# A change to a kernel

A Trainium2 kernel in raw Bass. Each change is traced through the code before it is run; then its result is given, and at the end why.

## The kernel

This version passes the check below. Parts that the changes do not touch are left out, as marked.

~~~python
from contextlib import ExitStack
import concourse.bass as bass
from concourse import mybir
ALU = mybir.AluOpType
ACT = mybir.ActivationFunctionType
AX = mybir.AxisListType
F32 = mybir.dt.float32
F16 = mybir.dt.float16
I32 = mybir.dt.int32
P = 128
HI, LO = 0, 1
PASSES = ((HI, HI), (LO, HI), (HI, LO))
# ... lines 13 to 22 left out
def build_program(nc, cond_gt, cond_er, xT, x, wc, mask, bias0, router, w0, wbase, bias1, lora_a, lora_b,
                  gate, w1, out):
    _, KT, N = xT.shape
    D = KT * P
    B = cond_er.shape[1]
    GH, _, TQ = wc.shape[1:4]
    Q = P // TQ
    E = gate.shape[2]
    S = N // B
    NT = N // P
    TPB = S // P
# ... lines 34 to 38 left out
    FS = [min(P, F - P * f) for f in range(FT)]
    SHARED = NEXP - E
    FLAT = NEXP * WE
    NP = NT
    PIECE = FLAT // NP
    SHARES = 8
    K_TOP = 2
    TILES = (N * K_TOP + E * (P - 1)) // P
    PAD = E // 2
    LOOPS = (TILES - 5) // 2
    TWO = NT // 2
    SF = SHARED * F
    REST = SF % P
    ST = SF // P + 1
    SR = [P] * (ST - 1) + [REST]
    DOWN_PASSES = [((HI, HI), (LO, HI), (HI, LO))] * (ST - 1) + [((HI, HI), (HI, LO))]
    EARLY = 3 * ST + 3
    DOWN = {EARLY + 1: 2}
    WARM = 8
    SCALED = {EARLY + 1: (0, 1), B * ST - 1: (2, 3)}
    ROW = 2 * D
    DUMMY = 2 * P
    ENTRIES = K_TOP * NT
    ND = B // 2
    NTD = ND * TPB
    NTR = NT - NTD
    TWO_D = NTD // 2
    DENSE = slice(0, NTD)
    SORTED = slice(NTD, NT)
    TILES0 = (NTR * P * K_TOP + E * (P - 1)) // P
    BURST = 4
# ... lines 70 to 82 stand in the diff
    slot_rows = nc.dram_tensor("slot_rows", (TILES0 * P, ROW), F16).ap()
    slot_out = nc.dram_tensor("slot_out", (TILES0 * P, D), F32).ap()
    with ExitStack() as ctx:
        def sb(name, shape, dt, where=ctx):
            return where.enter_context(nc.sbuf_tensor(name, shape, dt))
        def sem(name):
            return ctx.enter_context(nc.semaphore(name))
        def flat(ap):
            return ap.rearrange("p a b -> p (a b)")
        xrow = sb("xrow", [P, NT, ROW], F16)
        hs = sb("hs", [P, 2, KT, N], F16)
        x1 = sb("x1", [P, NT, D], F32)
        w1s = sb("w1s", [P, 2, FLAT], F16)
        wls = sb("wls", [P, B, 2, KT, D], F16)
# ... lines 97 to 103 left out
        ident16 = sb("ident16", [P, P], F16)
        before = sb("before", [P, P], F16)
# ... lines 106 to 120 left out
        t1 = sb("t1", [P, NT, E], F32)
        t2 = sb("t2", [P, NT, E], F32)
        lg = sb("lg", [P, NT, E], F32)
        ex = sb("ex", [P, NT, E], F32)
        oh1 = sb("oh1", [P, NT, E], F32)
        oh2 = sb("oh2", [P, NT, E], F32)
        coef = sb("coef", [P, NT, E], F32)
        sel16 = sb("sel16", [P, 2 * NT, E], F16)
        st = sb("st", [P, 9, NT], F32)
        M1, K1, M2, SUM, S2, REC, BIAS, W1, W2 = (st[:, i, :] for i in range(9))
        cnt = sb("cnt", [P, E], I32)
        scan = sb("scan", [P, 2, PAD + E], F32)
        base = sb("base", [P, E], F32)
        idx = sb("idx", [P, 2, NT], I32)
        tef = sb("tef", [1, TILES], F32)
        te = sb("te", [1, TILES], I32)
# ... lines 137 to 143 stand in the diff
        xs = xrow[:].rearrange("p t (a k n) -> p t a k n", a=2, k=KT)
        l0 = ExitStack()
        w0_raw = sb("w0_raw", [P, PAIRS, KT, PW], F32, l0)
        first = ExitStack()
        mask_in = sb("mask_in", [P, KT * D], F32, first)
        stack = sb("stack", [P, Q], F32, first)
        mix = sb("mix", [P, GH * B, Q], F32, first)
        warm = sb("warm", [P, 512], F16, first)
        wacc = sb("wacc", [P, B, KT * D], F32, first)
        first.close()
        second = ExitStack()
        piece = sb("piece", [P, 2, PIECE], F32, second)
        la = sb("la", [P, D], F32, second)
        lb = sb("lb", [P, D], F32, second)
# ... lines 158 to 160 left out
        zrow = sb("zrow", [P, ROW], F16, second)
        second.close()
        l0.close()
        sil = sb("sil", [P, 2, S], F32)
        prod = sb("prod", [P, 2, S], F32)
        yg0 = sb("yg0", [P, K_TOP, TPB, D], F32)
        rows = sb("rows", [P, 2, ROW], F16)
        rT = sb("rT", [P, 2, 2, KT, P], F16)
        ract = sb("ract", [P, 2, 2, F], F16)
        aT = sb("aT", [P, 2, FT, 2, P], F16)
        yb = sb("yb", [P, 2, D], F32)
        acts = sb("acts", [P, 2, ST, 2, S], F16)
        hot_lo = yg0[:].rearrange("p k t d -> p (k t d)").bitcast(F16).rearrange("p (n m) -> p n m", n=ENTRIES)
        hot_hi = wls[:].rearrange("p b a k d -> p (b a k d)")[:, 0:ENTRIES * 2 * TILES].rearrange(
            "p (n a i) -> p n a i", n=ENTRIES, a=2)
        wc_in = x1[:].rearrange("p a b -> p (a b)").rearrange("p (h k q w) -> p h k q w", h=GH, k=KT, q=TQ)
        w0_in = [w0_raw[:, j] for j in range(PAIRS)]
# ... lines 178 to 187 stand in the diff
        bank = [ctx.enter_context(nc.psum_tensor(f"bank{i}", [P, 512], F32)) for i in range(8)]
        bank16 = [b[:].bitcast(F16) for b in bank]
        rank0 = bank[4][:, D:D + NTR * E + E]
        rank1 = bank[6][:, D:D + NT * E + E]
        slot_sums = bank[7][:, D + NT * E:D + NT * E + 2 * TILES]
        names = (
            "s_y",
            "s_mask",
            "s_small",
            "s_lw",
            "s_tok",
            "s_const",
            "s_pool",
# ... lines 201 to 222 left out
            "s_rt0",
            "s_rows0",
# ... lines 225 to 230 left out
            "s_cmb0",
# ... lines 232 to 279 left out
        sm = {n: sem(n) for n in names}
# ... lines 281 to 284 left out
        s_piece = [sem(f"s_piece{c}") for c in range(NP)]
        s_row = [sem(f"s_row{c}") for c in range(2)]
        s_load0 = [sem(f"s_load0{c}") for c in range(DEEP)]
        s_kept0 = [sem(f"s_kept0{c}") for c in range(DEEP)]
        s_top = [sem(f"s_top{c}") for c in range(NTR)]
# ... lines 290 to 292 left out
        PARTS = [slice(0, TPB), slice(TPB, NT)]
        ALL = slice(0, NT)
        block = ctx.enter_context(nc.Block())
        def w_gu(hl, k, g, f):
            full = SF - REST
            o = k * 2 * SF + (g * full + f * P if f < ST - 1 else 2 * full)
            return w1s[:, hl, o:o + (P if f < ST - 1 else 2 * REST)]
        def w_dn(hl, f):
            o = KT * 2 * SF + f * D
            return w1s[:, hl, o:o + D]
# ... lines 303 to 310 left out
        def gate_logits(layer, tiles):
            o = tiles.start * E + (D if layer and tiles.start >= NTD else 0)
            return bank[6 + layer][:, o:o + (tiles.stop - tiles.start) * E]
        def burst(i):
            u = i - BURST_AT
            return range(u * BURST, min((u + 1) * BURST, TILES0)) if 0 <= u < BURSTS else ()
        def turned_rows(i):
            u = burst(i)
            return [t for t in ((*range(2),) if i == BURST_AT else ()) + tuple(s + 2 for s in u) if t < TILES0]
# ... lines 320 to 335 left out
        def _(sp):
            sp.dma_start(ycol[:], cond_gt).then_inc(sm["s_y"], 16)
            for k in range(KT):
                for h in range(GH):
                    sp.dma_start(wc_in[:, h, k], wc[:, h, k]).then_inc(s_wc[h * KT + k], 16)
            sp.dma_start(mask_in[:], mask).then_inc(sm["s_mask"], 16)
            def load_x(c):
                sp.dma_start(x_in[c], xT[:, :, c * S:(c + 1) * S]).then_inc(s_xin[c], 16)
            def load_w0(j):
                sp.dma_start(w0_in[j], w0[:, :, j * PW:(j + 1) * PW]).then_inc(s_w0in[j], 16)
# ... lines 346 to 351 left out
            sp.wait_ge(sm["s_mixed"], B)
            sp.dma_start(x1[:, 0:TPB], x[:, 0:TPB]).then_inc(s_x1[0], 16)
            load_w0(2)
            load_w0(3)
            sp.dma_start(x1[:, TPB:NT], x[:, TPB:NT]).then_inc(s_x1[1], 16)
            sp.wait_ge(sm["s_h"], B * KT)
            sp.wait_ge(sm["s_const"], 1)
            sp.dma_start(la[:], lora_a).then_inc(sm["s_lw"], 16)
            sp.dma_start(lb[:], lora_b).then_inc(sm["s_lw"], 16)
            sp.dma_start(wb_in[:], wbase).then_inc(sm["s_lw"], 16)
            def keep(c):
                sp.wait_ge(sm["s_rows"], (c + 1) * TPB)
                sp.dma_start(token_store[c * S:(c + 1) * S, :].rearrange("(t p) w -> p t w", p=P),
                             xrow[:, c * TPB:(c + 1) * TPB]).then_inc(sm["s_tok"], 16)
# ... lines 366 to 373 stand in the diff
                sp.dma_start(rows0[i % DEEP], slot_rows[i * P:(i + 1) * P, :]).then_inc(s_load0[i % DEEP], 16)
            def keep_out0(i):
                sp.wait_ge(sm["s_y0"], i + 1)
                sp.dma_start(slot_out[i * P:(i + 1) * P, :], yb0[i % DEEP]).then_inc(s_kept0[i % DEEP], 16)
# ... lines 378 to 384 stand in the diff
                if n == 2:
                    clear(TILES0 // 2, TILES0)
            keep(0)
# ... lines 388 to 406 stand in the diff
            for c in range(B):
                for k in range(K_TOP):
                    at = DUMMY + k * N + c * S
                    sp.dma_start(yg[c][:, k], results[at:at + S, :].rearrange("(t p) d -> p t d", p=P)
                                 ).then_inc(s_yg[c], 16)
            for t in range(0, NT, 2):
                sp.wait_ge(sm["s_acc"], t + 2)
                sp.wait_ge(sm["s_cmb"], t + 2)
                sp.dma_start(out[:, t:t + 2], x1[:, t:t + 2]).then_inc(sm["s_out"], 16)
            sp.wait_ge(sm["s_out"], 16 * TWO)
        @block.gpsimd
        def _(pool):
            done = [0]
# ... lines 420 to 433 left out
                           allow_small_or_imprecise_dtypes=True)
            nc.gpsimd.iota(dummy[:, TILES - 1:TILES], [[0, 1]], base=(TILES - 1) % 2 * P, channel_multiplier=1,
                           allow_small_or_imprecise_dtypes=True)
            nc.gpsimd.iota(rank_e[:], [[-1, E]], base=E, channel_multiplier=0, allow_small_or_imprecise_dtypes=True)
            nc.gpsimd.iota(tile_no[:], [[1, TILES], [0, E]], base=0, channel_multiplier=0,
                           allow_small_or_imprecise_dtypes=True)
            nc.gpsimd.memset(scan[:], 0.0)
            nc.gpsimd.memset(sel16[:], 0.0)
            nc.gpsimd.memset(zrow[:], 0.0)
            link(nc.gpsimd.memset(ones16[:], 1.0))
            nc.gpsimd.affine_select(out=ident16[:], in_=ones16[:], compare_op=ALU.is_equal, fill=0.0, base=0,
                                    pattern=[[-1, P]], channel_multiplier=1)
            nc.gpsimd.affine_select(out=before[:], in_=ones16[:], compare_op=ALU.is_gt, fill=0.0, base=0,
# ... lines 447 to 453 stand in the diff
                if share == SHARES - 1:
                    ins.then_inc(sm["s_pclo"], 1)
            def low_parts(n):
# ... lines 457 to 468 stand in the diff
                low_parts(n)
            pool.wait_ge(sm["s_slots0"], 1)
            pool.wait_ge(sm["s_zero"], 16 * 2)
            for t in range(NTR):
                for k in range(K_TOP):
# ... lines 474 to 489 stand in the diff
            pool.wait_ge(sm["s_rowid"], 1)
            def fetch(i):
                if i >= 2:
                    pool.wait_ge(sm["s_ra"], i - 1)
                pool.indirect_dma_start(rows[:, i % 2], None, token_store,
                                        bass.IndirectOffsetOnAxis(row_in[:, i:i + 1], 0)).then_inc(s_row[i % 2], 16)
            def put(i):
                pool.wait_ge(sm["s_ry"], i + 1)
                pool.indirect_dma_start(results, bass.IndirectOffsetOnAxis(row_out[:, i:i + 1], 0),
                                        yb[:, i % 2], None).then_inc(s_put[i % 2], 16)
            for s in range(-4, TILES + 1):
                if known(s + 4):
                    fetch(s + 4)
                if known(s - 1):
                    put(s - 1)
            for t in range(NT):
# ... lines 506 to 509 left out
                nc.gpsimd.tensor_tensor(x1[:, t], x1[:, t], yg[c][:, 0, q], ALU.add).then_inc(sm["s_add1"], 1)
        @block.scalar
        def _(act):
            def h_hi(layer, c):
                act.wait_ge(sm["s_bsc"], 1)
                for o in range(KT):
                    i = layer * B * KT + c * KT + o
                    act.wait_ge(sm["s_h"], i + 1)
                    nc.scalar.activation(hs[:, HI, o, c * S:(c + 1) * S], h_bank(i)[:], ACT.Identity,
                                         bias=b_sc[:, layer, o:o + 1]).then_inc(sm["s_hhi"], 1)
            def w0_hi(j):
                act.wait_ge(s_w0in[j], 16)
                nc.scalar.activation(w0s[:, HI, :, j * PW:(j + 1) * PW], w0_in[j], ACT.Copy,
# ... lines 523 to 532 left out
            nc.scalar.activation(rs[:, :, HI], rin[:], ACT.Copy, scale=SW).then_inc(sm["s_rsp"], 1)
# ... lines 534 to 541 left out
            w0_hi(1)
            h_hi(0, 3)
            w0_hi(2)
            w0_hi(3)
            act.wait_ge(s_x1[0], 16)
            def add_bias(t):
                nc.scalar.activation(x1[:, t], x1[:, t], ACT.Identity, bias=BIAS[:, t:t + 1]).then_inc(sm["s_bias"], 1)
            def tr_hi(m):
                act.wait_ge(sm["s_tr"], m + 1)
                nc.scalar.activation(xs[:, 2 * m:2 * m + 2, HI], turned(m), ACT.Copy, scale=SX).then_inc(sm["s_trhi"], 1)
            def copy_rows(c, tiles=(0, TPB - 1)):
                for t in range(c * TPB + tiles[0], c * TPB + tiles[1] + 1):
                    act.wait_ge(sm["s_rt"], t + 1)
                    nc.scalar.activation(xrow[:, t], bank16[4 + t % 2][:, 0:2 * D],
# ... lines 556 to 566 stand in the diff
                nc.scalar.activation(piece[:, n % 2], piece[:, n % 2], ACT.Copy, scale=SW).then_inc(sm["s_pcsc"], 1)
# ... lines 568 to 578 stand in the diff
                    act.wait_ge(s_kept0[i % DEEP], 16 * (i // DEEP))
                nc.scalar.activation(yb0[i % DEEP], bank[6 + i % 2][:, D:2 * D], ACT.Copy).then_inc(sm["s_y0"], 1)
            def wl_hi(b):
                act.wait_ge(sm["s_wlf"], b + 1)
                nc.scalar.activation(flat(wls[:, b, HI]), wl[:, b % 2], ACT.Copy).then_inc(sm["s_wlhi"], 1)
            for m in range(TWO_D):
                if m == 1:
                    exps(1, PARTS[1], 1.0 / (SH0 * SW))
                if m == 3:
                    h_hi(1, 0)
                split_piece(2 * m)
                if m >= 1:
                    tr_hi(m - 1)
                wl_hi(m)
                if m == 0:
                    act.wait_ge(sm["s_comb"], 2 * E)
                    act.wait_ge(sm["s_r0"], 1)
# ... lines 596 to 612 stand in the diff
            def shared_act(i):
                c, f, p = i // ST, i % ST, side(i)
                M = SR[f]
                gate = bank[2 * p][0:P] if f < ST - 1 else bank[2 * p][REST:2 * REST]
                if i == 0:
                    tr_hi(TWO_D - 1)
                act.wait_ge(sm["s_gu"], i + 1)
                if i >= 2:
                    act.wait_ge(sm["s_prod"], i - 1)
                nc.scalar.activation(sil[0:M, p], gate, ACT.Silu, scale=1.0 / (SH1 * SW)).then_inc(sm["s_sil"], 1)
                if i == 1:
                    h_hi(1, 1)
                if i == 8:
                    copy_rows(1, (0, 1))
                if i == 9:
                    copy_rows(1, (2, 3))
                for t in burst(i)[:1]:
                    out0(t)
                act.wait_ge(sm["s_prod"], i + 1)
                if f == 0 and c >= 2:
                    act.wait_ge(sm["s_dn"], (c - 1) * TPB)
                nc.scalar.activation(acts[0:M, c % 2, f, HI], prod[0:M, p], ACT.Copy).then_inc(sm["s_ahi"], 1)
                for t in burst(i)[1:]:
# ... lines 636 to 666 stand in the diff
                i, q = s + 1, 1 - par
                if known(i):
                    act.wait_ge(sm["s_rg"], i + 1)
                    if again(i):
                        act.wait_ge(sm["s_rprod"], i - 1)
                    nc.scalar.activation(sil[:, q, 0:F], bank[2 * q][:, 0:F], ACT.Silu,
                                         scale=1.0 / (SH1 * SW)).then_inc(sm["s_rsil"], 1)
                    act.wait_ge(sm["s_rprod"], i + 1)
                    if again(i):
                        act.wait_ge(sm["s_rc"], i - 1)
                    nc.scalar.activation(ract[:, q, HI], prod[:, q, 0:F], ACT.Copy).then_inc(sm["s_rhi"], 1)
                i = s - 1
                if known(i):
# ... lines 680 to 682 left out
                    nc.scalar.activation(yb[:, q], bank[6 + q][:, 0:D], ACT.Copy).then_inc(sm["s_ry"], 1)
# ... lines 684 to 686 left out
            for i in range(EARLY, B * ST):
                shared_act(i)
                for c in SCALED.get(i, ()):
                    act.wait_ge(s_yg[c], 16 * K_TOP)
                    act.wait_ge(sm["s_w1"], 1)
                    for t in range(c * TPB, (c + 1) * TPB):
                        y = yg[c][:, 0, t % TPB]
                        nc.scalar.activation(y, y, ACT.Copy, scale=W1[:, t:t + 1]).then_inc(sm["s_scaled"], 1)
        @block.vector
        def _(dve):
# ... lines 697 to 701 left out
            def h_lo(layer, c):
                for o in range(KT):
                    i = layer * B * KT + c * KT + o
                    dve.wait_ge(sm["s_hhi"], i + 1)
                    nc.vector.scalar_tensor_tensor(hs[:, LO, o, c * S:(c + 1) * S], h_bank(i)[:],
                                                   b_sc[:, layer, o:o + 1], hs[:, HI, o, c * S:(c + 1) * S],
# ... lines 708 to 712 left out
            def w0_lo(j):
                dve.wait_ge(sm["s_w0hi"], j + 1)
                cols = slice(j * PW, (j + 1) * PW)
                nc.vector.scalar_tensor_tensor(w0s[:, LO, :, cols], w0_in[j], SW, w0s[:, HI, :, cols],
# ... lines 717 to 731 left out
            nc.vector.scalar_tensor_tensor(rs[:, :, LO].rearrange("p a k e -> p a (k e)"),
                                           rin[:].rearrange("p a k e -> p a (k e)"), SW,
                                           rs[:, :, HI].rearrange("p a k e -> p a (k e)"),
# ... lines 735 to 740 left out
            def per_expert(a):
                return a.unsqueeze(1).to_broadcast([P, NT, E])
# ... lines 743 to 758 left out
            def selected(tiles, s):
                n = NT + (tiles.start if s == "s_sel" else 0)
                nc.vector.tensor_copy(sel16[:, n:n + tiles.stop - tiles.start], t1[:, tiles]).then_inc(sm[s], 1)
            def shares0(part, tiles):
                dve.wait_ge(sm["s_exp"], part + 1)
# ... lines 764 to 776 left out
            def take_logits(layer, part, tiles):
                dve.wait_ge(sm["s_log"], 4 + part if layer else 2 * part + 1)
                at = gate_logits(layer, tiles).rearrange("p (t e) -> p t e", e=E)
                ins = nc.vector.tensor_copy(lg[:, tiles], at)
                ins.then_inc(sm["s_lg"], 1)
                dve.wait_ge(sm["s_lg"], 2 * layer + part + 1)
# ... lines 783 to 791 left out
            def tr_lo(m):
                dve.wait_ge(sm["s_trhi"], m + 1)
                nc.vector.scalar_tensor_tensor(xs[:, 2 * m:2 * m + 2, LO], turned(m), SX, xs[:, 2 * m:2 * m + 2, HI],
# ... lines 795 to 806 left out
            def wl_lo(b):
                dve.wait_ge(sm["s_wlhi"], b + 1)
                nc.vector.tensor_tensor(flat(wls[:, b, LO]), wl[:, b % 2], flat(wls[:, b, HI]),
# ... lines 810 to 840 left out
            def slots0():
                slot_numbers(rank0[:, 0:NTR * E], SORTED)
# ... lines 843 to 848 left out
            def tile_experts0():
                over = prod[0:1, 0, 0:TILES0 * E].rearrange("p (t e) -> p t e", e=E)
                link(nc.vector.tensor_tensor(over, tile_no[:, 0:TILES0],
                                             scan[0:1, 1, PAD:].unsqueeze(1).to_broadcast([1, TILES0, E]), ALU.is_ge))
                link(nc.vector.tensor_reduce(tef[:, 0:TILES0], over, AX.X, ALU.add))
                nc.vector.tensor_scalar(te0[:], tef[:, 0:TILES0], float(E - 1), float(D), ALU.min,
                                        ALU.mult).then_inc(sm["s_idx0"], 1)
            def operand0(i):
                dve.wait_ge(sm["s_t0"], i + 1)
                if i >= 2:
                    dve.wait_ge(sm["s_m0"], i - 1)
                nc.vector.tensor_copy(rT0[:, i % 2].rearrange("p a k n -> p (a k n)").bitcast(F32),
                                      bank[4 + i % 2][:, D:2 * D]).then_inc(sm["s_x0"], 1)
            def combine0(t):
                for k in range(K_TOP):
                    for a in range(2):
                        r = t - NTD + a
                        if k == 0:
                            dve.wait_ge(s_top[r], 16 * K_TOP)
# ... lines 868 to 874 stand in the diff
                slot_numbers(rank1[:, 0:NT * E], ALL)
                link(nc.vector.tensor_copy(idx[:], st[:, 7:9]))
                link(nc.vector.tensor_scalar(idx[:], idx[:], 7, None, ALU.arith_shift_right))
                link(nc.vector.tensor_copy(slot_hi[:], idx[:].rearrange("p k t -> p (k t)")))
                nc.vector.scalar_tensor_tensor(slot_lo[:], slot_hi[:], -float(P),
                                               st[:, 7:9].rearrange("p k t -> p (k t)"),
                                               ALU.mult, ALU.add).then_inc(sm["s_slots"], 1)
                dve.wait_ge(sm["s_slots"], 1)
            def hot_lanes(k):
                for n in range(k * ENTRIES // TPB, (k + 1) * ENTRIES // TPB):
                    nc.vector.tensor_scalar(hot_lo[:, n], lane16[:], slot_lo[:, n:n + 1], None, ALU.is_equal)
            def hot_tiles(step):
                shape = [P, ENTRIES, TILES]
# ... lines 888 to 896 left out
            def slot_tokens():
# ... lines 898 to 904 left out
                link(nc.vector.tensor_scalar(aux_f[:], inv[:, 1], NT + 1.5, -float(N), ALU.is_gt, ALU.mult))
# ... lines 906 to 917 left out
            def combine(t):
                c, q = t // TPB, t % TPB
                dve.wait_ge(sm["s_add1"], t + 1)
                nc.vector.scalar_tensor_tensor(x1[:, t], yg[c][:, 1, q], W2[:, t:t + 1], x1[:, t],
                                               ALU.mult, ALU.add).then_inc(sm["s_cmb"], 1)
            def shared_dve(i):
# ... lines 924 to 941 left out
                low = acts[:, c % 2, f, LO] if f < ST - 1 else acts[REST:2 * REST, c % 2, f, HI]
                nc.vector.tensor_tensor(low, prod[0:M, p], acts[0:M, c % 2, f, HI],
# ... lines 944 to 946 left out
            def accumulate(c, tiles=(), quarters=range(TPB)):
                if c == B - 1:
                    dve.wait_ge(sm["s_cmb"], NT)
                for q in quarters:
                    t = c * TPB + q
                    dve.wait_ge(sm["s_dn"], t + 1)
                    nc.vector.scalar_tensor_tensor(x1[:, t], bank[4 + q][:, 0:D], 1.0 / (SA * SW), x1[:, t],
# ... lines 954 to 958 left out
            for m in range(TWO_D):
# ... lines 960 to 963 left out
                for j in range(PAIRS):
                    n = 2 * (m * PAIRS + j)
                    for h in range(2):
                        e = 2 * j + h
                        for a in range(2):
# ... lines 969 to 973 left out
                            nc.vector.scalar_tensor_tensor(x1[:, t], bank[(n + a) % 4][:, h * D:(h + 1) * D],
                                                           coef[:, t, e:e + 1], x1[:, t], ALU.mult,
# ... lines 976 to 983 left out
                    if m == 2 and j == 0:
                        dve.wait_ge(sm["s_rank0"], 1)
                        groups(rank0[:, NTR * E:])
# ... lines 987 to 1005 left out
            for i in range(EARLY):
                shared_dve(i)
                if i == 9:
                    dve.wait_ge(sm["s_m0"], TILES0)
# ... lines 1010 to 1033 left out
                if i == 14:
                    dve.wait_ge(sm["s_rank"], 1)
                    groups(rank1[:, NT * E:])
# ... lines 1037 to 1047 left out
            def step(s, par):
# ... lines 1049 to 1066 left out
                if known(i):
# ... lines 1068 to 1072 left out
                    nc.vector.tensor_tensor(ract[:, q, LO], prod[:, q, 0:F], ract[:, q, HI],
# ... lines 1074 to 1078 left out
            for i in range(EARLY, B * ST):
# ... lines 1080 to 1083 left out
                elif TPB <= t < 2 * TPB:
# ... lines 1085 to 1087 left out
            for t in range(t, NT):
# ... lines 1089 to 1091 left out
        def _(pe):
            def group(out_ap, terms, s=None):
                for i, (l, r) in enumerate(terms):
                    mm = nc.tensor.matmul(out_ap, l, r, start=(i == 0), stop=(i == len(terms) - 1))
                if s is not None:
                    mm.then_inc(sm[s], 1)
                return mm
# ... lines 1099 to 1102 left out
            for k in range(KT):
                for h in range(GH):
                    pe.wait_ge(s_wc[h * KT + k], 16)
                    for b in range(B):
                        for q in range(TQ):
                            mm = nc.tensor.matmul(bank[b][q * Q:(q + 1) * Q, k * D:(k + 1) * D], mix[:, h * B + b],
                                                  wc_in[:, h, k, q], start=(h == 0), stop=(h == GH - 1))
                        if h == GH - 1 and k == KT - 1:
                            mm.then_inc(sm["s_mixed"], 1)
# ... lines 1112 to 1125 left out
            def logits(layer, c):
                pe.wait_ge(sm["s_hlo"], (layer * B + c + 1) * KT)
                for t in range(c * TPB, (c + 1) * TPB):
                    mm = group(gate_logits(layer, slice(t, t + 1)),
                               [(hs[:, a, k, t * P:(t + 1) * P], rs[:, layer, b, k, :])
                                for k in range(KT) for a, b in PASSES])
                if c % 2 == 1 or (layer == 0 and c == 0):
                    mm.then_inc(sm["s_log"], 1)
# ... lines 1134 to 1141 left out
            def lora(b):
# ... lines 1143 to 1145 left out
                for k in range(KT):
                    mm = nc.tensor.matmul(bank[7][:, k * D:(k + 1) * D], la[:, k * P:(k + 1) * P], lbw[:, b % 2],
                                          start=True, stop=True)
                mm.then_inc(sm["s_lora"], 1)
            def transposes(m):
                if m < TWO_D:
                    pe.wait_ge(sm["s_comb"], (m + 1) * 2 * E)
                else:
                    pe.wait_ge(sm["s_cmb0"], (m - TWO_D + 1) * 2 * K_TOP)
                    pe.wait_ge(sm["s_prod"], ND * ST - 1 + (m - TWO_D) // 2)
                if m == 0:
                    pe.wait_ge(sm["s_bias"], 2)
                    pe.wait_ge(sm["s_lg"], 2)
                elif m < TWO_D:
                    pe.wait_ge(sm["s_trlo"], m)
                for a in range(2):
# ... lines 1162 to 1178 stand in the diff
                nc.tensor.matmul(out_ap[:, 0:n * E], before[:], sel[:, NT * E:(NT + n) * E], start=True, stop=False)
                for d in range(1, n):
                    nc.tensor.matmul(out_ap[:, 0:n * E], ones16[:], sel[:, (NT - d) * E:(NT + n - d) * E],
                                     start=False, stop=(d == n - 1))
                for t in range(NT, NT + n):
                    mm = nc.tensor.matmul(out_ap[:, n * E:n * E + E], ones16[:], sel[:, t * E:(t + 1) * E],
                                          start=(t == NT), stop=(t == NT + n - 1))
                mm.then_inc(sm[s], 1)
            def token_rows(c, tiles):
                for t in range(c * TPB + tiles[0], c * TPB + tiles[1] + 1):
                    if t >= 2:
                        pe.wait_ge(sm["s_rows"], t - 1)
                    for a in range(2):
                        for k in range(KT):
                            o = (a * KT + k) * P
                            mm = nc.tensor.transpose(bank16[4 + t % 2][:, o:o + P], hs[:, a, k, t * P:(t + 1) * P],
                                                     ident16[:])
                    mm.then_inc(sm["s_rt"], 1)
            def layer1_input(c):
                pe.wait_ge(sm["s_trlo"], (c + 1) * TPB // 2)
# ... lines 1199 to 1205 stand in the diff
                    pe.wait_ge(sm["s_acc"], (c - ND) * TPB + KT)
                project1(c)
            for m in range(TWO_D):
                for j in range(PAIRS):
                    if m == 0:
                        pe.wait_ge(sm["s_w0lo"], j + 1)
                        if j < 2:
                            pe.wait_ge(sm["s_hlo"], (j + 2) * KT)
                    for a in range(2):
                        n = 2 * (m * PAIRS + j) + a
                        if n >= 4:
                            pe.wait_ge(sm["s_comb"], 2 * (n - a - 4) + 3 + a)
                        t = 2 * m + a
                        group(bank[n % 4][:], [(hs[:, x, k, t * P:(t + 1) * P], w0s[:, y, k, j * PW:(j + 1) * PW])
                                               for k in range(KT) for x, y in PASSES], "s_ffn")
                    if j == (m == 0):
                        lora(m)
                    if m == 0 and j == 1:
# ... lines 1224 to 1233 stand in the diff
                            layer1_input(0)
                        if j == 2:
                            pe.wait_ge(sm["s_hlo"], (B + 1) * KT)
                            token_rows(0, (0, 1))
                        if j == 3:
                            pe.wait_ge(sm["s_wlf"], B)
                            logits(1, 0)
                            token_rows(0, (2, 3))
            def down(c, parts=(range(ST),), quarters=range(TPB)):
                for part in parts:
                    pe.wait_ge(sm["s_alo"], c * ST + part[-1] + 1)
                    for q in quarters:
                        if part[0] == 0:
                            if c == 0:
                                pe.wait_ge(sm["s_rows"], ND * TPB)
# ... lines 1249 to 1251 left out
                            if c == 1:
                                pe.wait_ge(sm["s_hlo"], (B + ND + 1) * KT)
                        for f in part:
                            for n, (a, b) in enumerate(DOWN_PASSES[f]):
                                mm = nc.tensor.matmul(bank[4 + q][:, 0:D],
                                                      acts[:, c % 2, f, a, q * P:(q + 1) * P], w_dn(b, f),
                                                      start=(f == 0 and n == 0), stop=(f == ST - 1 and n == 1))
                        if part[-1] == ST - 1:
                            mm.then_inc(sm["s_dn"], 1)
            def gate_up(i, between=None):
                c, f, p = i // ST, i % ST, side(i)
                if i in (ND * ST, ND * ST + 1):
                    pe.wait_ge(sm["s_trlo"], TWO_D + 2 * (i - ND * ST) + 2)
                if i == 0:
                    pe.wait_ge(sm["s_pclo"], -(-SHARED * WE // PIECE))
                if i >= 2:
                    pe.wait_ge(sm["s_prod"], i - 1)
                else:
                    pe.wait_ge(sm["s_comb"], NTD * E - 4 + 4 * i)
                for g in range(2 if f < ST - 1 else 1):
                    if g and between is not None:
                        transposes(between)
                    mm = group(bank[2 * p + g][0:P if f < ST - 1 else 2 * REST],
                               [(w_gu(a, k, g, f), hs[:, b, k, c * S:(c + 1) * S])
                                for k in range(KT) for a, b in PASSES])
                mm.then_inc(sm["s_gu"], 1)
            def operand_rows(i):
                pe.wait_ge(s_load0[i % DEEP], 16 * (i // DEEP + 1))
                if i >= 2:
                    pe.wait_ge(sm["s_x0"], i - 1)
                for a in range(2):
                    for k in range(KT):
                        o = (a * KT + k) * P
                        mm = nc.tensor.transpose(bank16[4 + i % 2][:, 2 * D + o:2 * D + o + P],
                                                 rows0[i % DEEP][:, o:o + P], ident16[:])
                mm.then_inc(sm["s_t0"], 1)
            def sorted_tile(i, expert_at):
# ... lines 1289 to 1291 left out
                group(bank[6 + i % 2][:, D:2 * D],
                      [(rT0[:, i % 2, a, k], w1s[:, b, bass.ds(expert_at + (W0 + k * E * D), D)])
# ... lines 1294 to 1298 left out
            def inverse():
                pe.wait_ge(sm["s_hot"], 1)
                for n in range(ENTRIES):
                    mm = nc.tensor.matmul(slot_sums, hot_lo[:, n],
                                          hot_hi[:, n].rearrange("p a i -> p (a i)"),
                                          start=(n == 0), stop=(n == ENTRIES - 1))
                mm.then_inc(sm["s_inv"], 1)
# ... lines 1306 to 1309 left out
            for i in range(EARLY):
# ... lines 1311 to 1329 left out
                for t in burst(i):
                    sorted_tile(t, places0[t % BURST])
                    if t + 2 < TILES0:
# ... lines 1333 to 1344 left out
                if i == 12:
                    pe.wait_ge(sm["s_acc"], ND * TPB)
# ... lines 1347 to 1350 left out
                if i == 14:
                    ranks(rank1, NT, "s_rank", "s_sel")
                if i == 18:
                    inverse()
            def step(s, par, down_at, gate_at):
                q = 1 - par
                i = s + 2
                if known(i):
# ... lines 1359 to 1361 left out
                    for a in range(2):
                        for k in range(KT):
                            o = (a * KT + k) * P
                            mm = nc.tensor.transpose(bank16[4][:, o:o + P], rows[:, par, o:o + P], ident16[:])
                    mm.then_inc(sm["s_ra"], 1)
                i = s - 1
                if known(i):
# ... lines 1369 to 1371 left out
                    group(bank[6 + q][:, 0:D],
                          [(aT[0:FS[f], q, f, a], w1s[0:FS[f], b, bass.ds(down_at + (KT * 2 * F + f * D), D)])
                           for f in range(FT) for a, b in PASSES], "s_rd")
                i = s
                if known(i):
                    pe.wait_ge(sm["s_rlo"], i + 1)
                    for f in range(FT):
                        for a in range(2):
                            o = (2 * f + a) * P
                            mm = nc.tensor.transpose(bank16[5][0:FS[f], o:o + P],
                                                     ract[:, par, a, f * P:f * P + FS[f]], ident16[:])
                    mm.then_inc(sm["s_rc"], 1)
                i = s + 2
                if known(i):
                    pe.wait_ge(sm["s_rx"], i + 1)
                    for g, done in enumerate(("s_rg", "s_ru")):
                        group(bank[2 * par + g][:, 0:F],
                              [(rT[:, par, a, k], w1s[:, b, bass.ds(gate_at + (k * 2 + g) * F, F)])
# ... lines 1390 to 1412 left out
def kernel(x, cond_8, L0_cond_weight, L0_cond_mask, L0_cond_bias, L0_ffn_router_w, L0_ffn_expert_weights,
# ... lines 1414 to 1418 left out
    Bb, S, D = x.shape
    N, KT = Bb * S, D // P
    E, R, _ = L1_cond_As.shape
# ... lines 1422 to 1472 left out
    return r.results[0]["out"].reshape(P, N // P, D).transpose(1, 0, 2).reshape(Bb, S, D)
~~~

## The check

Each version is built for the chip and then run in the instruction-level simulator with its race detector on. The run must end, and the outputs must be finite and agree with the reference within bounds. A version can fail by a data race, a semaphore race, a deadlock, NaN or inf, wrong values, a read of memory that it has not written, or a refusal by the build. The simulator fills memory that was never written with NaN and refuses most reads of bytes that still belong to an earlier tile.

## Change 1, to the kernel above

~~~diff
--- before.py
+++ after.py
@@ -70,13 +70,11 @@
     BURST_AT = 2
     BURSTS = -(-TILES0 // BURST)
     DEEP = 4
+    SPLIT_AT = {0: (8, 2), 2: (9, 0), 3: (9, 1), 4: (10, 0), 5: (10, 1), 6: (11, 0), 7: (11, 1), 8: (12, 0),
+                10: (12, 1), 12: (13, 2), 14: (14, 2), 16: (15, 2)}
+    PIECE_AT = {3: 9, 10: 10, 17: 11}
     W0 = FLAT - KT * E * D
-    YG3 = W0 - K_TOP * TPB * D
-    ROWS0 = YG3 - DEEP // 2 * ROW
-    YB0 = ROWS0 - 2 * D
-    FREE = YB0 // PIECE
-    KEPT = -(-W0 // PIECE)
-    ORDER = [*range(FREE), *range(KEPT, NP), *range(FREE, KEPT)]
+    KEPT = W0 // PIECE
     w1_flat = w1.rearrange("p e w -> p (e w)")
     token_store = nc.dram_tensor("token_store", (N, ROW), F16).ap()
     results = nc.dram_tensor("results", (DUMMY + K_TOP * N, D), F32).ap()
@@ -137,7 +135,6 @@
         te4 = sb("te4", [1, LOOPS, 4], I32)
         exp_warm = sb("exp_warm", [1, 1], F32)
         rT0 = sb("rT0", [P, 2, 2, KT, P], F16)
-        yb_near = sb("yb_near", [P, 2, D], F32)
         idx0 = sb("idx0", [P, K_TOP, NTR], I32)
         part0 = sb("part0", [P, K_TOP, NTR], F32)
         te0 = sb("te0", [1, TILES0], I32)
@@ -178,10 +175,8 @@
         w0s = w1s[:, :, W0:FLAT].rearrange("p a (k w) -> p a k w", k=KT)
         x_in = [w1s[:, hl, FLAT - 4 * KT * PW - (n + 1) * 2 * KT * S:FLAT - 4 * KT * PW - n * 2 * KT * S].bitcast(F32)
                 .rearrange("p (k w) -> p k w", k=KT) for hl in range(2) for n in range(2)]
-        rows0 = [w1s[:, b % 2, ROWS0 + b // 2 * ROW:ROWS0 + (b // 2 + 1) * ROW] for b in range(DEEP)]
-        yb0 = [yb_near[:, b] for b in range(2)] + [w1s[:, b, YB0:YB0 + 2 * D].bitcast(F32) for b in range(2)]
-        yg_top = [[yg0[:, k] for k in range(K_TOP)],
-                  [w1s[:, k, YG3:W0].bitcast(F32).rearrange("p (t d) -> p t d", t=TPB) for k in range(K_TOP)]]
+        rows0 = [hs[:, a, k, (ND + 1) * S:(ND + 2) * S] for a in range(2) for k in range(KT)]
+        yb0 = [hs[:, a, k, ND * S:(ND + 1) * S].bitcast(F32) for a in range(2) for k in range(KT)]
         YW = 2 * K_TOP * TPB * D
         yg = [yg0[:]] + [w1s[:, HI, FLAT - (n + 1) * YW:FLAT - n * YW].bitcast(F32)
                          .rearrange("p (k t d) -> p k t d", k=K_TOP, t=TPB) for n in range(B - 1)]
@@ -366,8 +361,7 @@
             def load_piece(n):
                 if n >= 2:
                     sp.wait_ge(sm["s_pclo"], n - 1)
-                i = ORDER[n]
-                sp.dma_start(piece[:, n % 2], w1_flat[:, i * PIECE:(i + 1) * PIECE]).then_inc(s_piece[n], 16)
+                sp.dma_start(piece[:, n % 2], w1_flat[:, n * PIECE:(n + 1) * PIECE]).then_inc(s_piece[n], 16)
             def load_rows0(i):
                 if i >= DEEP:
                     sp.wait_ge(sm["s_t0"], i - DEEP + 1)
@@ -378,7 +372,7 @@
             def clear(first, end):
                 sp.dma_start(slot_rows[first * P:end * P, :].rearrange("(t p) w -> p t w", p=P),
                              zrow[:].unsqueeze(1).to_broadcast([P, end - first, ROW])).then_inc(sm["s_zero"], 16)
-            for n in range(FREE - 2):
+            for n in range(8):
                 load_piece(n)
                 if n == 1:
                     clear(0, TILES0 // 2)
@@ -388,19 +382,20 @@
             sp.wait_ge(sm["s_placed"], 16 * K_TOP * NTR)
             for i in range(DEEP):
                 load_rows0(i)
-            load_piece(FREE - 2)
+            load_piece(8)
+            for i in range(DEEP, DEEP + 2):
+                load_rows0(i)
             for i in range(TILES0):
-                if i + DEEP < TILES0:
-                    load_rows0(i + DEEP)
+                if i + DEEP + 2 < TILES0:
+                    load_rows0(i + DEEP + 2)
                 keep_out0(i)
-                if i == BURST:
-                    load_piece(FREE - 1)
-            for n in range(FREE, NP):
-                if n == FREE + 1:
-                    keep(1)
+                if i in PIECE_AT:
+                    load_piece(PIECE_AT[i])
+            load_piece(9 + len(PIECE_AT))
+            keep(1)
+            for n in range(10 + len(PIECE_AT), NP):
                 load_piece(n)
-                if n == NP - 2:
-                    keep(2)
+            keep(2)
             keep(3)
             sp.wait_ge(s_put[0], 16 * ((TILES + 1) // 2))
             sp.wait_ge(s_put[1], 16 * (TILES // 2))
@@ -447,7 +442,7 @@
                                     pattern=[[1, P]], channel_multiplier=-1).then_inc(sm["s_const"], 1)
             def low_part(n, share):
                 part = slice(share * PIECE // SHARES, (share + 1) * PIECE // SHARES)
-                at = slice(ORDER[n] * PIECE + part.start, ORDER[n] * PIECE + part.stop)
+                at = slice(n * PIECE + part.start, n * PIECE + part.stop)
                 if share == 0:
                     pool.wait_ge(sm["s_pcsc"], n + 1)
                 ins = nc.gpsimd.tensor_tensor(w1s[:, LO, at], piece[:, n % 2, part], w1s[:, HI, at], ALU.subtract)
@@ -457,12 +452,14 @@
                 for share in range(SHARES):
                     low_part(n, share)
             def place(t, k):
-                pool.wait_ge(sm["s_rows0"], t + 1)
+                pool.wait_ge(sm["s_rows0"], t // 2 + 1)
                 pool.indirect_dma_start(slot_rows, bass.IndirectOffsetOnAxis(idx0[:, k, t:t + 1], 0),
                                         xrow[:, NTD + t], None).then_inc(sm["s_placed"], 16)
             def take(t):
+                if t >= TPB:
+                    pool.wait_ge(sm["s_cmb0"], K_TOP * 2 * ((t - TPB) // 2 + 1))
                 for k in range(K_TOP):
-                    pool.indirect_dma_start(yg_top[t // TPB][k][:, t % TPB], None, slot_out,
+                    pool.indirect_dma_start(yg0[:, k, t % TPB], None, slot_out,
                                             bass.IndirectOffsetOnAxis(idx0[:, k, t:t + 1], 0)
                                             ).then_inc(s_top[t], 16)
             for n in range(4):
@@ -474,16 +471,16 @@
                     place(t, k)
                     i = t * K_TOP + k
                     low_part(4 + i // SHARES, i % SHARES)
-            for n in range(6, FREE):
+            for n in range(6, 12):
                 low_parts(n)
             for b in range(DEEP):
                 pool.wait_ge(s_kept0[b], 16 * len(range(b, TILES0, DEEP)))
             for t in range(TPB):
                 take(t)
-            low_parts(FREE)
+            low_parts(12)
             for t in range(TPB, NTR):
                 take(t)
-            for n in range(FREE + 1, NP):
+            for n in range(13, NP):
                 low_parts(n)
             pool.wait_ge(sm["s_pclo"], NP)
             pool.wait_ge(sm["s_tok"], 16 * B)
@@ -556,11 +553,9 @@
                                          ACT.Copy).then_inc(sm["s_rows"], 1)
             def piece_hi(n):
                 act.wait_ge(s_piece[n], 16)
-                if ORDER[n] >= KEPT:
+                if n >= KEPT:
                     act.wait_ge(sm["s_m0"], TILES0)
-                elif ORDER[n] >= FREE:
-                    act.wait_ge(sm["s_cmb0"], K_TOP * NTR)
-                nc.scalar.activation(w1s[:, HI, ORDER[n] * PIECE:(ORDER[n] + 1) * PIECE], piece[:, n % 2], ACT.Copy,
+                nc.scalar.activation(w1s[:, HI, n * PIECE:(n + 1) * PIECE], piece[:, n % 2], ACT.Copy,
                                      scale=SW).then_inc(sm["s_pchi"], 1)
             def piece_scaled(n):
                 act.wait_ge(sm["s_pchi"], n + 1)
@@ -568,11 +563,11 @@
             def split_piece(n):
                 piece_hi(n)
                 piece_scaled(n)
-            def copy_rows0(tiles):
-                for t in tiles:
-                    act.wait_ge(sm["s_rt0"], t - NTD + 1)
-                    nc.scalar.activation(xrow[:, t], bank16[4 + t % 2][:, 0:2 * D],
-                                         ACT.Copy).then_inc(sm["s_rows0"], 1)
+            def copy_rows0(pair):
+                act.wait_ge(sm["s_rt0"], pair + 1)
+                nc.scalar.activation(xrow[:, NTD + 2 * pair:NTD + 2 * pair + 2],
+                                     bank16[4 + pair % 2][:, 0:2 * ROW].rearrange("p (t w) -> p t w", t=2),
+                                     ACT.Copy).then_inc(sm["s_rows0"], 1)
             def out0(i):
                 act.wait_ge(sm["s_m0"], i + 1)
                 if i >= DEEP:
@@ -596,17 +591,17 @@
                     add_bias(0)
                     add_bias(1)
                 if m == 1:
-                    copy_rows0(range(NTD, NTD + TPB))
+                    copy_rows0(0)
+                    copy_rows0(1)
                     act.wait_ge(s_x1[1], 16)
                     act.wait_ge(sm["s_r0"], 2)
                 if m + 1 < TWO_D:
                     add_bias(2 * m + 2)
                     add_bias(2 * m + 3)
                 if m == 1:
-                    copy_rows0(range(NTD + TPB, NT))
-                if m >= 2:
-                    for t in range(NTD + (m - 2) * TPB, NTD + (m - 1) * TPB):
-                        add_bias(t)
+                    copy_rows0(2)
+                if m == 2:
+                    copy_rows0(3)
                 if m == 3:
                     copy_rows(0)
                 split_piece(2 * m + 1)
@@ -636,31 +631,26 @@
                     out0(t)
             for i in range(EARLY):
                 shared_act(i)
-                if i in (2, 4):
-                    piece_hi(FREE - 3 + i // 2)
-                if i in (3, 5):
-                    piece_scaled(FREE - 3 + i // 2)
-                if i in (8, 10):
-                    piece_hi(FREE - 4 + i // 2)
-                if i in (9, 11):
-                    piece_scaled(FREE - 4 + i // 2)
+                if i in (0, 1):
+                    for t in range(NTD + i * TPB, NTD + (i + 1) * TPB):
+                        add_bias(t)
+                if i in SPLIT_AT:
+                    n, whole = SPLIT_AT[i]
+                    if whole != 1:
+                        piece_hi(n)
+                    if whole != 0:
+                        piece_scaled(n)
                 if i == 10:
                     exps(2, DENSE, 1.0 / (SH1 * SW))
                 if i == 11:
                     tr_hi(4)
-                    piece_hi(FREE + 2)
                     tr_hi(5)
-                    piece_scaled(FREE + 2)
                     h_hi(1, 2)
                     tr_hi(6)
                     tr_hi(7)
                     h_hi(1, 3)
                 if 12 <= i < 16:
                     copy_rows(2 + (i - 12) // 2, (i % 2 * 2, i % 2 * 2 + 1))
-                if i in (12, 14, 16):
-                    piece_hi(FREE + 3 + (i - 12) // 2)
-                if i in (13, 15, 17):
-                    piece_scaled(FREE + 3 + (i - 12) // 2)
                 if i == 15:
                     exps(3, SORTED, 1.0 / (SH1 * SW))
             def step(s, par):
@@ -868,7 +858,7 @@
                             dve.wait_ge(sm["s_bias"], t + a + 1)
                         else:
                             dve.wait_ge(sm["s_cmb0"], K_TOP * (t - NTD) + a + 1)
-                        nc.vector.scalar_tensor_tensor(x1[:, t + a], yg_top[r // TPB][k][:, r % TPB],
+                        nc.vector.scalar_tensor_tensor(x1[:, t + a], yg0[:, k, r % TPB],
                                                        part0[:, k, r:r + 1], x1[:, t + a], ALU.mult,
                                                        ALU.add).then_inc(sm["s_cmb0"], 1)
             def slots():
@@ -1162,17 +1152,17 @@
                     for k in range(KT):
                         mm = nc.tensor.transpose(turned(m)[:, a, k], x1[:, 2 * m + a, k * P:(k + 1) * P], ident[:])
                 mm.then_inc(sm["s_tr"], 1)
-            def rows_of_layer0(tiles):
+            def rows_of_layer0(pair):
                 pe.wait_ge(sm["s_hlo"], B * KT)
-                for t in tiles:
-                    if t >= NTD + 2:
-                        pe.wait_ge(sm["s_rows0"], t - NTD - 1)
+                if pair >= 2:
+                    pe.wait_ge(sm["s_rows0"], pair - 1)
+                for t in range(2):
                     for a in range(2):
                         for k in range(KT):
-                            o = (a * KT + k) * P
-                            mm = nc.tensor.transpose(bank16[4 + t % 2][:, o:o + P], hs[:, a, k, t * P:(t + 1) * P],
-                                                     ident16[:])
-                    mm.then_inc(sm["s_rt0"], 1)
+                            o = ((t * 2 + a) * KT + k) * P
+                            at = (NTD + 2 * pair + t) * P
+                            mm = nc.tensor.transpose(bank16[4 + pair % 2][:, o:o + P], hs[:, a, k, at:at + P], ident16[:])
+                mm.then_inc(sm["s_rt0"], 1)
             def ranks(out_ap, n, s, after):
                 pe.wait_ge(sm[after], 1 if n < NT else 2)
                 sel = sel16[:].rearrange("p t e -> p (t e)")
@@ -1199,7 +1189,7 @@
                 pe.wait_ge(sm["s_wllo"], c + 1)
                 if c == 0:
                     pe.wait_ge(sm["s_slots0"], 1)
-                    pe.wait_ge(sm["s_rows0"], NTR)
+                    pe.wait_ge(sm["s_rows0"], NTR // 2)
                 if c == 1:
                     pe.wait_ge(sm["s_rows"], TPB)
                 if c >= ND:
@@ -1224,10 +1214,12 @@
                         logits(0, B - 1)
                     if j == 1 and m >= 1:
                         transposes(m - 1)
-                    if m == 1:
-                        rows_of_layer0(range(NTD + 2 * j, NTD + 2 * j + 2))
+                    if m == 1 and j != 2:
+                        rows_of_layer0(min(j, 2))
+                    if m == 2 and j == 2:
+                        rows_of_layer0(3)
                     if m == 2 and j == 0:
-                        pe.wait_ge(sm["s_rows0"], NTR)
+                        pe.wait_ge(sm["s_rows0"], 3)
                         ranks(rank0, NTR, "s_rank0", "s_sel0")
                     if m == 3:
                         if j == 0:
~~~

### Trace

1. The diff, in order.
- Constants: `SPLIT_AT`, `PIECE_AT` new; `FREE`, `ORDER`, `YG3`, `ROWS0`, `YB0` go; `KEPT` becomes a floor.
- `yb_near` goes. `rows0`, `yb0` move to the sorted columns of `hs`. `yg_top` goes.
- sync: pieces load in plain order, 8 first, then 8, three through `PIECE_AT`, then the rest. Rows are prefetched 6 ahead.
- gpsimd: `place` counts pairs; `take` reuses `yg0` behind `s_cmb0`; low parts are 6..11, 12, 13...
- scalar: `piece_hi` loses its `s_cmb0` wait; `copy_rows0(pair)`; biases of tiles 8..15 move to i = 0, 1; splits follow `SPLIT_AT`.
- vector: `combine0` reads `yg0`.
- tensor: `rows_of_layer0(pair)` fills a whole bank 4 or 5; rank0 waits for 3; `layer1_input(0)` waits for `NTR // 2`.

2. Sizes. Four weight pairs, with `x_in` and `w0s` meeting at W0, fit D=256, KT=2, E=8, B=4, NT=16, NTR=8. The old splits run to FREE+5=15, so FREE=10. Then 10 <= (FLAT-7680)/(FLAT/16) < 11 gives FLAT in 20480..24575. The new KEPT is floor(16-65536/FLAT), 12 or 13. F=352, two shared experts, ten in all, fits exactly: FLAT=21760, PIECE=1360, ST=6, EARLY=21, W0=17664, KEPT=12. TILES0 = (2048+1016)//128 = 23. Bursts sit at i=2..7.

3. Does a piece overwrite `w0s` while layer 0 reads it? Piece 11 ends at 16320, below 17664. Piece 12 spans 16320..17680 and crosses W0, but 12 >= KEPT, so `act.wait_ge(sm["s_m0"], TILES0)` guards it. The floor is what puts piece 12 behind this wait. In the other size cases the piece holding W0 is still index KEPT. Piece 12's high part comes at i=8, after the burst of i=7, so the wait can be met.

4. Are the new `rows0` legal and free? `hs[:, a, k, 3S:4S]` is 512 fp16, equal to ROW; four views, DEEP=4. The first load follows `s_placed` = 16*2*8. Each place follows `s_rows0`, which follows `s_rt0`, the completion of the transposes reading those columns. `logits(0, 3)` is upstream of the slot numbers. Reuse waits for `s_t0 >= i-3`.

5. `yb0` is 512 fp16 seen as 256 fp32, 4-byte aligned, on columns 2S:3S. `out0(i)` waits for `s_m0`, and from i=4 for `s_kept0[i%4] >= 16*(i//4)`: i=4 needs 16, i=22 needs 80. Could `h_hi(1, 2)` overwrite a store still in flight? Its input needs transposes of combined tiles, hence `s_cmb0`, hence `s_top`, and gpsimd takes only after every `s_kept0` reached its full count. That chain also covers `h_lo`.

6. Takes. t=4 waits for `s_cmb0 >= 4`, t=5 for 4, t=6 and 7 for 8. `combine0(8)` makes 2*2=4 increments and is the reader of lanes 0 and 1; `combine0(10)` reads 2 and 3. So each overwritten lane has been read. Could `hot_lo`, which aliases `yg0`, be written before the last combine? It needs `slot_lo`, from `slots()` after rank1, whose sorted logits depend on all combined tiles.

7. `rows_of_layer0`. Offset ((t*2+a)*2+k)*128 ends at 1024 fp16, exactly 2 KiB. Pairs 0,1,2 run at m=1 with j=0,1,3; pair 3 at m=2, j=2. Pair 2 needs `s_rows0 >= 1`, pair 3 needs 2; both same-bank predecessors are thus copied. All layer-0 `h` is consumed by `s_hlo >= 8`. The copy has matching [P,2,512] shapes.

8. rank0 lives in the upper half of bank 4. It waits for 3, so pair 2 is out; pair 3 uses bank 5. `layer1_input(0)` waits for 4. Does scalar reach copy 2 before PE blocks on it? `copy_rows0(2)` sits in m=1 after waits on `s_x1[1]` and `s_r0`; PE has signalled `s_rt0` 3 at the end of m=1. `copy_rows0(3)` follows `tr_hi(1)`, fed at m=2, j=1, and PE then reaches j=2.

9. Places: t=0,1 need 1; t=4,5 need 3; t=6,7 need 4. Interleaved low parts 4 and 5 need `s_pcsc` 5 and 6, from the m=2 splits. Piece 7's load needs `s_pclo` 6, reached there, and its split is at m=3.

10. sync order against scalar. At i=3, load of row 9 needs `s_t0` 6; PE makes operand 5 in the burst of i=2. `keep_out0(3)` needs `s_y0` 4, issued inside `shared_act(2)`, before `piece_hi(9)`. At i=10, row 16 needs `s_t0` 13; the burst of i=4 reaches operand 13, and piece 10's high part is after `shared_act(4)`. At i=17, `s_y0` 18 comes in the burst of i=6, before piece 11. Piece 12 loads after `s_y0` 23, from i=7, and is read at i=8. The calls 10+3=13..15 complete the sixteen, with `keep(1)` satisfied by i=9 copies.

11. Pieces alternate two buffers. `load_piece(n)` waits for `s_pclo >= n-1`, so the low part of n-2 has finished. Piece 8 at i=0 is loaded after placement, and nothing in placement waits for scalar i=0.

12. Does `low_parts(12)` before `take(4)` lock? It needs `piece_scaled(12)`, now after `shared_act(10)`, which needs `s_prod` 11. If vector waited for `s_top[4]` before `shared_dve(10)`, a cycle would exist. Those combine calls are left out. PE's sorted transposes themselves demand `s_prod` of 11 and 12, which fits combines from i=10 onward; the printed lines show no cycle, but do not exclude one.

13. Biases still come in tile order 0..15; `s_bias` t+a+1 is met for t >= 8 after i=0 and i=1. `x1` tiles 8..15 were awaited at m=1. The hidden users of `BIAS` are not judged.

14. Weighing. No race or coverage gap was found in the printed code. The riskiest new access is the `yg0` overwrite by the later takes, closed by `pool.wait_ge(sm["s_cmb0"], ...)`; next is `yb0` in `hs`, closed by the full `s_kept0` waits. The residual risk is the hang of step 12. The forecast is a pass.

Verdict before the run: it passes the check (chance of passing: 77 in 100).

### Result

The version passed the check.

## Why change 1 passed

A near version deadlocked:

~~~text
DeadlockException: Deadlock detected!
simulate(): machine quiescent with 25 timeline(s) still parked — deadlock:
  core 0 I-1143: parked on SemWait { wait: SyncWait { sync_type: semaphore, id: 211, ant_name: Some("s_piece12"), wait_mode: sem_ge_imm, wait_value: Some(16), wait_reg: None }, receive_overhead_ns: 4 }
  core 0 I-1892: parked on SemWait { wait: SyncWait { sync_type: semaphore, id: 162, ant_name: Some("s_sil"), wait_mode: sem_ge_imm, wait_value: Some(10), wait_reg: None }, receive_overhead_ns: 11 }
[cut]
~~~

From that version to this one:

~~~diff
--- before.py
+++ after.py
@@ -392,6 +392,7 @@
                 if i in PIECE_AT:
                     load_piece(PIECE_AT[i])
+            load_piece(9 + len(PIECE_AT))
             keep(1)
-            for n in range(9 + len(PIECE_AT), NP):
+            for n in range(10 + len(PIECE_AT), NP):
                 load_piece(n)
             keep(2)
~~~

The weakest place is the sync queue after the layer-0 stores. It issues in program order, so a wait in `keep(1)` holds back every later load. `keep(1)` waits for `s_rows` of (1+1)*4 = 8. Rows 6 and 7 are copied by `copy_rows(1, (2, 3))` inside `shared_act(9)`. Before that, `SPLIT_AT` entry `8: (12, 0)` runs `piece_hi(12)`, whose first line is `act.wait_ge(s_piece[n], 16)`. Piece 12 must therefore be loaded before `keep(1)`.

This version does that: `load_piece(9 + len(PIECE_AT))` is `load_piece(12)`, ahead of `keep(1)`. It needs only `s_pclo` 11 and the 23 stores. Their bursts end at i=7, and piece 10 is split at i=4 and 5.

The near version ran `keep(1)` first. `s_rows` stopped at 6, since `copy_rows(1, (0, 1))` at i=8 adds only rows 4 and 5. The message shows a wait on `s_piece12` for 16, which is scalar's in `piece_hi(12)`. It also shows a wait on `s_sil` for 10, likely vector's for the activation that `shared_act(9)` never issued. The sync wait on `s_rows` is not among the lines kept, but the code forces it. The rule comes from the code: a queue's waits block what stands after them. The message confirms the result.

On a chip. No chip run of this version is shown, and a pass in the simulator leaves that open.

The trace in hindsight. The forecast was right. Step 10 decided it: it put piece 12 after `s_y0` 23 and its reading at i=8, and `keep(1)` at the i=9 copies. Those facts contain the cycle that the opposite order makes, but the step never said that this order matters, and step 14 ranked the `yg0` and `yb0` reuse as riskier. Step 2's F=352 and FLAT=21760 are a fit to unprinted sizes, and step 12 rested on left-out combine calls. The result settles step 12's doubt for the simulated run: no cycle there. Step 13's hidden users of `BIAS` gave no fault in that run either.

To carry over. When loads and stores on one in-order queue are reordered, compare each store's wait with the engine stage that produces it. Check that no load issued after the store is needed at an earlier stage of that same engine.
